# A change to a kernel

A Trainium2 kernel in raw Bass. Each change is traced through the code before it is run; then its result is given, and at the end why.

## The inputs

From the reference program:

~~~python
kernel_name = 'mk_hybrid_d1_jaxref_r8_972ff3'
~~~

The reference program's inputs, by name, type and shape:

~~~text
L0_attn_a_query: float32 [4, 512, 128]
L0_attn_a_W_qkv: float32 [384, 128]
L0_attn_a_b_qkv: float32 [384]
L0_attn_a_W_out: float32 [128, 128]
L0_attn_a_b_out: float32 [128]
L0_attn_a_weight_q: float32 [16, 3, 8]
L0_attn_a_weight_v: float32 [16, 3, 8]
L0_attn_b_Wq: float32 [128, 128]
L0_attn_b_bq: float32 [128]
L0_attn_b_Wk: float32 [128, 128]
L0_attn_b_bk: float32 [128]
L0_attn_b_Wv: float32 [128, 128]
L0_attn_b_bv: float32 [128]
L0_attn_b_Wo: float32 [128, 128]
L0_attn_b_bo: float32 [128]
L0_attn_b_Ws: float32 [16, 128]
L0_attn_b_bs: float32 [16]
L0_ffn_Wg: float32 [128, 8]
L0_ffn_W1: float32 [8, 128, 256]
L0_ffn_W2: float32 [8, 256, 128]
~~~

## The kernel

This version passes the check below. Parts that the changes do not touch are left out, as marked.

~~~python
from contextlib import ExitStack
import concourse.bass as bass
from concourse import mybir
F32 = mybir.dt.float32
F16 = mybir.dt.float16
BF16 = mybir.dt.bfloat16
ALU = mybir.AluOpType
ACT = mybir.ActivationFunctionType
AX_X = mybir.AxisListType.X
P = 128
B, L, D = 4, 512, 128
T = L // P
H, DH = 16, 8
GROUPS, HG = 4, 4
E, HID = 8, 256
HALVES = HID // P
N_GLOBAL = 64
K_TOP = L // 4
ROUNDS = K_TOP // 8
SLOT = 32
# ... lines 21 to 24 left out
TAKEN = -3.0e38
# ... lines 26 to 29 left out
UNITS_Q = HG * (T + 2)
UNITS = HG * T + HG + HG // 2
ROWS = T + 2
LEAD = 8
PT_RING = 8
SCORE_RING = 3
PART = DH + 1
NG = B * GROUPS
class Steps:
    def __init__(self, eng, sem):
        self.eng, self.sem, self.n = eng, sem, 0
    def link(self, ins):
        self.n += 1
        ins.then_inc(self.sem, 1)
        self.eng.wait_ge(self.sem, self.n)
def key_range(t):
    return max(t - 1, 0), min(t + 1, T - 1) + 1
# ... lines 47 to 54 stand in the diff
    return range(scored(g * UNITS + u - 1), scored(g * UNITS + u))
def row_unit(u):
    return min(u // HG, T + 1), u - HG * min(u // HG, T + 1)
def row_of(unit):
# ... lines 59 to 69 stand in the diff
    order += [("norm", NG - 1)] + [("tail", B - 1, k) for k in range(4)]
    uses = {}
    for u in order:
# ... lines 73 to 76 left out
def build(nc, x, w_qv, w_out, haar, haar_inv, chan, rows, w_gate, w1, w2, w_qkv, w_s, w_o,
          ident, band_q, band_k, tri, iota, tie, kshift, out):
    ctx = ExitStack()
    with ctx:
        def sb(name, shape, dt=F32):
            return ctx.enter_context(nc.sbuf_tensor(name, shape, dt))
        def sem(name):
            return ctx.enter_context(nc.semaphore(name))
# ... lines 85 to 88 left out
        CHAN = sb("CHAN", [P, 10])
        ROW = sb("ROW", [P, 5 * D])
# ... lines 91 to 94 left out
        WS = sb("WS", [P, SLOT])
        WO = sb("WO", [P, D])
        IDENT = sb("IDENT", [P, P])
        BANDQ = sb("BANDQ", [P, 3 * P])
        BANDK = sb("BANDK", [P, 2, P], BF16)
# ... lines 100 to 102 left out
        IDB = sb("IDB", [P, P], BF16)
        IDH = sb("IDH", [P, P], F16)
        TRI = sb("TRI", [P, 2, P], BF16)
        IOTA = sb("IOTA", [P, P], BF16)
        TIE = sb("TIE", [P, E, E])
        KSH = sb("KSH", [P, 3])
        WPROD = sb("WPROD", [P, 3])
        BQV = sb("BQV", [P, 2])
        HALF = sb("HALF", [P, T])
        ZERO = sb("ZERO", [P, 1])
        X = sb("X", [P, B * T, D])
        XNT_ALL = sb("XNT_ALL", [P, B * L])
# ... lines 115 to 117 left out
        POS = sb("POS", [P, T, P])
        STAT = {n: sb(f"STAT_{n}", [P, T, 6]) for n in "agct"}
        MV = {n: sb(f"MV_{n}", [P, T, 2]) for n in "agct"}
        VE = {n: sb(f"VE_{n}", [P, T]) for n in "agct"}
        RSTD = {n: sb(f"RSTD_{n}", [P, T]) for n in "agct"}
        XN = {n: sb(f"XN_{n}", [P, T, D]) for n in "agct"}
# ... lines 124 to 130 left out
        GL = sb("GL", [P, T, E])
        GE = sb("GE", [P, T, E])
        GP = sb("GP", [P, T, E])
# ... lines 134 to 141 stand in the diff
        SEL = sb("SEL", [P, T, P], BF16)
        QST = [sb(f"QST{n}", [P, T, H, SLOT], F16) for n in range(2)]
        KST = [sb(f"KST{n}", [P, T, H, SLOT], F16) for n in range(2)]
        V32 = [sb(f"V32{n}", [P, T, H, SLOT]) for n in range(2)]
        VR = sb("VR", [P, T, H, DH])
        V3 = [sb(f"V3{n}", [P, T, H, 3, DH], BF16) for n in range(2)]
        VGZ = [sb(f"VGZ{n}", [P, H, SLOT]) for n in range(2)]
        OH = [sb(f"OH{n}", [P, HG, T, P], BF16) for n in range(2)]
        QT1 = [sb(f"QT1{n}", [P, L], F16) for n in range(2)]
# ... lines 151 to 161 stand in the diff
        SUM2 = sb("SUM2", [P, T * HG, DH])
        AT = sb("AT", [P, T, D])
        ATT = CS
        BANK = [ctx.enter_context(nc.psum_tensor(f"BANK{n}", [P, 512], F32)) for n in range(8)]
        UP_BANK, DOWN_BANK = BANK[0:2], BANK[2:4]
        A_BANK, C_BANK = BANK[4:7], BANK[7]
        OUT_BANK = BANK[0]
        P2_BANK = BANK[1:4]
        P1_BANK = BANK[4:7]
        MISC = BANK[7]
# ... lines 172 to 180 left out
        S = {n: sem(n) for n in names}
        F = [{n: sem(f"ffn{f}_{n}") for n in ("up", "relu", "square", "square_act", "down", "acc")}
# ... lines 183 to 188 left out
        def full(*use):
            return USES[use] + 1
        def free(*use):
            return USES[use]
        def seq(b):
            return slice(b * T, (b + 1) * T)
# ... lines 195 to 201 stand in the diff
        @block.sync
        def _(sp):
            sp.dma_start(X[:, seq(0), :], x[:, seq(0), :]).then_inc(S["x0_in"], 16)
            for dst, src in ((HAAR[:, :], haar), (WQV[:, :], w_qv),
# ... lines 206 to 208 left out
                sp.dma_start(dst, src).then_inc(S["first_in"], 16)
            for b in range(1, B):
                sp.dma_start(X[:, seq(b), :], x[:, seq(b), :]).then_inc(S["x_in"], 16)
            for dst, src in ((W1[:, :, :], w1), (W2[:, :, :, :], w2), (WQKV[:, :], w_qkv),
# ... lines 213 to 215 left out
                sp.dma_start(dst, src).then_inc(S["rest_in"], 16)
            def spread(g, lo, hi, done):
                for i in range(HG):
                    r = slice(32 * i, 32 * i + 32)
# ... lines 220 to 226 stand in the diff
            for b in range(B):
                sp.wait_ge(F[1]["acc"], b * E + E)
                sp.dma_start(out[:, seq(b), :], X[:, seq(b), :]).then_inc(S["stored"], 16)
            sp.wait_ge(S["stored"], 16 * B)
        @block.gpsimd
        def _(pool):
            steps = Steps(pool, S["pool_step"])
            link = steps.link
# ... lines 235 to 238 left out
            def with_bias(b, row):
                bias = ROW[:, row * D:(row + 1) * D].unsqueeze(1).to_broadcast([P, T, D])
                return nc.gpsimd.tensor_tensor(XB[b % 2][:, :, :], X[:, seq(b), :], bias, ALU.add)
# ... lines 242 to 313 left out
            nc.gpsimd.tensor_copy(IDH[:, :], IDENT[:, :]).then_inc(S["consts_ready"], 1)
            pool.wait_ge(S["consts_ready"], 1)
            for b in range(B):
                if b + 1 < B:
                    with_bias(b + 1, 0).then_inc(S["a_xb"], 1)
# ... lines 319 to 322 left out
                if b + 1 < B:
                    rstd("g", b + 1)
                if b + 2 < B:
# ... lines 326 to 354 stand in the diff
                    attended(g - 1)
                if g % GROUPS == 0 and 2 <= b + 1 < B:
                    stacks(b + 1)
                if g % GROUPS == 1 and 2 <= b + 1 < B:
# ... lines 359 to 362 left out
        def _(act):
            def a_step(s, a):
                if s == 0:
                    act.wait_ge(S["a_haar"], a + 1)
                    nc.scalar.copy(HXT[:, :], A_BANK[0][:, :]).then_inc(S["a_haar_s"], 1)
                elif s == 1:
                    for n, dst in enumerate((QS, VS)):
                        act.wait_ge(S["a_qv"], 2 * a + n + 1)
                        src = A_BANK[1 + n][:, :].rearrange("p (t c) -> p t c", t=T)
                        dv = dst[:, :].rearrange("p (t c) -> p t c", t=T)
                        c = BANDS[0][1]
                        nc.scalar.activation(dv[:, :, 0:c], src[:, :, 0:c], ACT.Identity, bias=BQV[:, n:n + 1])
                        nc.scalar.copy(dv[:, :, c:P], src[:, :, c:P]).then_inc(S["a_qv_s"], 1)
                elif s == 2:
                    act.wait_ge(S["a_coef"], a + 1)
                    nc.scalar.copy(CS[:, :], A_BANK[0][:, :]).then_inc(S["a_coef_s"], 1)
                elif s == 5:
                    act.wait_ge(S["g_t"], a + 1)
                    nc.scalar.copy(XNT_ALL[:, cols(a)], A_BANK[2][:, :]).then_inc(S["g_t_s"], 1)
                elif s == 6:
                    act.wait_ge(S["g_sub"], a + 1)
                    nc.scalar.activation(GE[:, :, :], GL[:, :, :], ACT.Exp).then_inc(S["g_exp"], 1)
# ... lines 385 to 391 stand in the diff
                    nc.scalar.activation(ATT[:, :], MISC[:, :], ACT.Copy, scale=1.0 / 3.0).then_inc(S["misc_free"], 1)
                elif k == 2:
                    act.wait_ge(S["misc_full"], full("tail", b, 2))
                    nc.scalar.copy(XNT_ALL[:, cols(b)], MISC[:, :]).then_inc(S["misc_free"], 1)
            def t_exp(b):
                act.wait_ge(S["misc_free"], free("tail", b, 3) + 1)
                nc.scalar.activation(GE[:, :, :], GL[:, :, :], ACT.Exp).then_inc(S["t_exp"], 1)
            def ffn(f, beside):
                s = F[f]
                def hidden(n):
                    for hh in range(HALVES):
                        u = n * HALVES + hh
                        act.wait_ge(s["up"], u + 1)
                        if n >= 2:
                            act.wait_ge(s["square_act" if hh else "square"], n - 1)
                        nc.scalar.activation(RELU[u % 4][:, :], UP_BANK[hh][:, :], ACT.Relu).then_inc(s["relu"], 1)
# ... lines 408 to 416 stand in the diff
                        hidden(n + 1)
                    beside(*divmod(n, E))
            def zero(dst):
                n = dst.shape[1]
                return nc.scalar.copy(dst, ZERO[:, 0:1].to_broadcast([P, n]))
# ... lines 422 to 424 left out
            last.then_inc(S["act_zero1"], 1)
            zero(V32[0][:].rearrange("p t h c -> p (t h c)"))
            act.wait_ge(S["bias_ready"], 1)
            for s in range(7):
                a_step(s, 0)
                if s == 2:
                    zero(V32[1][:].rearrange("p t h c -> p (t h c)"))
                    for vgz in VGZ:
                        zero(vgz[:].rearrange("p h c -> p (h c)"))
# ... lines 434 to 448 stand in the diff
            def local_keys_qk(g):
                if g >= 2:
                    act.wait_ge(KEYS_IN[g % 2], spread_done(g - 2))
                nc.scalar.activation(KALL[g % 2][:, 0:L], MISC16[:, L:2 * L], ACT.Identity, bias=KSH[:, LOCAL:LOCAL + 1])
# ... lines 453 to 458 stand in the diff
            def probability(g, u):
                r, n = row_unit(u)
                u += g * UNITS
# ... lines 462 to 468 left out
            def outputs(g):
                act.wait_ge(S["pv_done"], (g + 1) * ROWS)
                if g:
                    act.wait_ge(S["misc_full"], full("norm", g - 1))
                nc.scalar.copy(OS[:, :], OUT_BANK[:, :]).then_inc(S["out_s"], 1)
            def stack_first_parts(b):
# ... lines 475 to 477 left out
                nc.scalar.copy(QST[b % 2][:, :, :, DH:2 * DH], q)
                nc.scalar.copy(KST[b % 2][:, :, :, 2 * DH:3 * DH], k).then_inc(S["stack_hi"], 1)
            def value_first_parts(b):
                act.wait_ge(S["pv_done"], (b - 1) * GROUPS * ROWS)
# ... lines 482 to 491 stand in the diff
                for u in range(UNITS):
                    probability(g, u)
# ... lines 494 to 523 left out
        def _(dve):
            steps = Steps(dve, S["dve_step"])
            link = steps.link
            def stats(n, b):
                for t in range(T):
                    last = nc.vector.bn_stats(STAT[n][:, t, :], X[:, b * T + t, :])
                link(last)
# ... lines 531 to 540 stand in the diff
                link(nc.vector.reduce_max(GM[:, :], logits, AX_X))
                nc.vector.tensor_tensor(GL[:, :, :], logits, GM[:, :].unsqueeze(2).to_broadcast([P, T, E]),
# ... lines 543 to 562 left out
            def a_step(s, a):
                if s == 1:
                    dve.wait_ge(S["a_qv_s"], 2 * a + 2)
                    q, v, pr = (z[:, :].rearrange("p (t c) -> p t c", t=T) for z in (QS, VS, PR))
                    for lo, hi, w in BANDS:
                        if w is None:
                            last = nc.vector.tensor_tensor(pr[:, :, lo:hi], q[:, :, lo:hi], v[:, :, lo:hi], ALU.mult)
                        else:
                            nc.vector.scalar_tensor_tensor(out=pr[:, :, lo:hi], in0=q[:, :, lo:hi], scalar=WPROD[:, w:w + 1],
                                                           in1=v[:, :, lo:hi], op0=ALU.mult, op1=ALU.mult)
                    last.then_inc(S["a_prod"], 1)
                elif s == 3:
                    dve.wait_ge(S["a_back"], a + 1)
                    dve.wait_ge(S["a_xb"], a + 1)
                    nc.vector.tensor_tensor(X[:, seq(a), :], A_BANK[1][:, :].rearrange("p (t d) -> p t d", t=T),
                                            XB[a % 2][:, :, :], ALU.add).then_inc(S["a_x1"], 1)
                    dve.wait_ge(S["a_x1"], a + 1)
                    stats("g", a)
                elif s == 4:
                    normalize("g", a)
                elif s == 6:
                    dve.wait_ge(S["g_logit"], a + 1)
                    gate_differences(A_BANK[0][:, 0:T * E].rearrange("p (t e) -> p t e", t=T), S["g_sub"])
                elif s == 7:
                    gate("g", a)
            def c_step(s, c):
                if s == 0:
# ... lines 590 to 596 stand in the diff
                    nc.vector.tensor_tensor(QKV[:, c * T + t, :], c_bank(c, t)[:, 0:3 * D], ROW[:, D:4 * D],
                                            ALU.add).then_inc(S["c_stored"], 1)
                elif s == 3 + T:
                    dve.wait_ge(S["c_qkv"], (c + 1) * (T + 1))
                    nc.vector.tensor_tensor(VG[64:128, c, :], c_bank(c, T)[64:128, 0:D], ROW[64:128, 3 * D:4 * D],
                                            ALU.add).then_inc(S["c_stored"], 1)
            def tail(b, k):
                if k == 1:
                    dve.wait_ge(S["misc_full"], full("tail", b, 1))
                    dve.wait_ge(S["t_xb"], b + 1)
                    nc.vector.tensor_tensor(X[:, seq(b), :], MISC[:, :].rearrange("p (t d) -> p t d", t=T), XB[b % 2][:, :, :],
                                            ALU.add).then_inc(S["misc_free"], 1)
# ... lines 609 to 617 left out
            def ffn(f, before, after):
                s = F[f]
                for n in range(B * E):
                    b, e = divmod(n, E)
                    before(b, e)
                    dve.wait_ge(s["down"], n + 1)
                    if e:
                        dve.wait_ge(s["acc"], n)
                    for t in range(T):
                        xt = X[:, b * T + t, :]
                        last = nc.vector.scalar_tensor_tensor(out=xt, in0=DOWN_BANK[n % 2][:, t * P:(t + 1) * P],
                                                              scalar=COMB[:, b * T + t, e:e + 1], in1=xt,
# ... lines 630 to 684 stand in the diff
                    dve.wait_ge(TOP_KEYS_IN[g % 2], spread_done(g - 2))
                nc.vector.tensor_scalar(KALL[g % 2][:, KS0:KW], MISC[:, 0:K_TOP], KSH[:, TOP:TOP + 1], None, ALU.add)
                nc.vector.reduce_sum(VSEL[g % 3][:, :, PART:PART + DH],
                                     MISC[:, K_TOP:K_TOP + HG * 3 * DH].rearrange("p (i s d) -> p i d s", i=HG, s=3),
                                     AX_X).then_inc(S["misc_free"], 1)
# ... lines 690 to 710 left out
            def divide(g):
                dve.wait_ge(S["misc_full"], full("norm", g))
# ... lines 713 to 717 left out
                nc.vector.tensor_tensor(NRM[:, :, :, :], v[:, :, :, 0:DH],
                                        RD[:, :, :].unsqueeze(3).to_broadcast([P, T * HG, 3, DH]),
                                        ALU.mult).then_inc(S["misc_free"], 1)
            def maxima(units):
# ... lines 722 to 736 stand in the diff
                        tail(b, 2)
                    if u == NORM_AT + 1 and g:
# ... lines 739 to 759 left out
        def _(pe):
            mm = nc.tensor.matmul
            def transposes(dst, src):
                for t in range(T):
                    last = nc.tensor.transpose(dst[:, t * P:(t + 1) * P], src[:, t, :], IDENT[:, :])
                return last
# ... lines 766 to 769 left out
            def a_step(s, a):
# ... lines 771 to 776 left out
                elif s == 1:
                    pe.wait_ge(S["a_haar_s"], a + 1)
                    for n in range(2):
                        mm(A_BANK[1 + n][:, :], WQV[:, n * D:(n + 1) * D], HXT[:, :], start=True, stop=True).then_inc(S["a_qv"], 1)
# ... lines 781 to 785 left out
                elif s == 3:
                    pe.wait_ge(S["a_coef_s"], a + 1)
# ... lines 788 to 793 stand in the diff
                    gating(A_BANK[0], a).then_inc(S["g_logit"], 1)
# ... lines 795 to 808 stand in the diff
                        last = mm(c_bank(c, T)[64:128, 0:D], XNT_ALL[:, c * L:c * L + N_GLOBAL], WQKV[:, 2 * D:3 * D],
                                  start=True, stop=True)
                    last.then_inc(S["c_qkv"], 1)
            def tail(b, k):
                pe.wait_ge(S["misc_free"], free("tail", b, k))
                if k == 0:
                    pe.wait_ge(S["att_done"], (b + 1) * GROUPS)
# ... lines 816 to 831 left out
            def transpose_qk(g):
                pe.wait_ge(S["stack"], g // GROUPS + 1)
                pe.wait_ge(S["misc_free"], free("qk", g))
                transpose_stack(MISC16[:, 0:L], QST[g // GROUPS % 2], g)
                transpose_stack(MISC16[:, L:2 * L], KST[g // GROUPS % 2], g).then_inc(S["misc_full"], 1)
            def ffn(f, beside, next_batch):
# ... lines 838 to 848 left out
                for n in range(B * E):
# ... lines 850 to 854 left out
                    pe.wait_ge(s["square"], n + 1)
                    pe.wait_ge(s["square_act"], n + 1)
                    if n >= 2:
# ... lines 858 to 864 stand in the diff
            def keep_busy(bank, n):
# ... lines 866 to 910 stand in the diff
                transpose_stack(MISC16[:, 0:L], QST[g // GROUPS % 2], g).then_inc(S["misc_full"], 1)
            def gather_kv(g):
                pe.wait_ge(S["stack_v"], g // GROUPS + 1)
                if g == 0:
                    pe.wait_ge(S["onehot_dve"], 1)
                else:
                    pe.wait_ge(S["onehot"], g)
                pe.wait_ge(S["misc_free"], free("kv", g))
# ... lines 919 to 927 left out
                last.then_inc(S["misc_full"], 1)
            def p1(g, w):
                i, t = q_unit(w)
                v = g * UNITS_Q + w
                if v >= SCORE_RING:
                    pe.wait_ge(S["max_done"], v - SCORE_RING + 1)
                bank = P1_BANK[v % SCORE_RING]
                q, k = QT1[g % 2], KZ[g % 3][i]
                if t < T:
                    if w == 0:
                        pe.wait_ge(S["misc_free"], free("qk", g) + 1)
                        pe.wait_ge(KEYS_IN[g % 2], spread_done(g))
# ... lines 940 to 946 stand in the diff
                        last = mm(bank[:, s * n:(s + 1) * n], q[:, s * P:(s + 1) * P], k[:, first:first + n], start=True, stop=True)
                last.then_inc(S["p1_done"], 1)
            def p2(g, r, n):
                u = g * UNITS + r * HG + n
                bank = P2_BANK[u % SCORE_RING]
# ... lines 952 to 970 left out
            def pv(g, r):
                count = HG // 2 if r == T + 1 else HG
# ... lines 973 to 992 left out
            def norm(g):
                pe.wait_ge(S["out_s"], g + 1)
                pe.wait_ge(S["misc_free"], free("norm", g))
# ... lines 996 to 1008 stand in the diff
                    if u == 0:
                        pe.wait_ge(S["misc_free"], free("again", g) + 1)
# ... lines 1011 to 1014 left out
                        pv(g, r - 1)
                    elif n == 1 and g:
# ... lines 1017 to 1024 stand in the diff
                        for k in tail_in(g):
                            tail(g // GROUPS - 1, k)
# ... lines 1027 to 1039 left out
def kernel(**inputs):
# ... lines 1041 to 1062 left out
    for level, first in ((3, 0), (3, 16), (2, 32), (1, 64)):
        n, half = 1 << level, 1 << (level - 1)
# ... lines 1065 to 1097 left out
~~~

## The check

Each version is built for the chip and then run in the instruction-level simulator with its race detector on. The run must end, and the outputs must be finite and agree with the reference within bounds. A version can fail by a data race, a semaphore race, a deadlock, NaN or inf, wrong values, a read of memory that it has not written, or a refusal by the build. The simulator fills memory that was never written with NaN and refuses most reads of bytes that still belong to an earlier tile. The race detector takes semaphore waits and drains, with what follows from them, as order. Queue order serves between TensorE's matmuls and transposes, except in the row-tile case below; on another engine it does not order a compute instruction's write after an earlier compute instruction's read, whatever the distance. It also counts as data races, when nothing orders them, two engines on one PSUM bank and 32-partition quadrant, reads included; two matmuls from different row tiles of one tiling mode into one bank and quadrant; and two Pool instructions in which different Q7 cores both read or both write the same 16 partitions, the cores being counted from each operand's start partition. A wait on an engine's compute instruction covers its earlier compute instructions. Most reads of SBUF or PSUM bytes last written under another tensor's name are refused, padding included.

## Change 1, to the kernel above

~~~diff
--- before.py
+++ after.py
@@ -47,8 +47,8 @@
 def q_unit(w):
     if w < HG * T:
         return divmod(w, T)
-    i, t = divmod(w - HG * T, 2)
-    return i, T + t
+    k, i = divmod(w - HG * T, HG)
+    return i, T + 1 - k
 def scored(u):
     return min(NG * UNITS_Q, UNITS_Q + LEAD + (u + 1) * UNITS_Q // UNITS)
 def scored_beside(g, u):
@@ -59,11 +59,22 @@
     g, u = divmod(unit, UNITS)
     return g * ROWS + min(u // HG, T + 1)
 QK_AT, NORM_AT, KV_AT, TAIL_AT, AGAIN_AT = 0, 9, 13, 16, 20
+PAIR = 2
+ROWS_SEL = PAIR * SLOT
+SCORES_AT = (2, 3)
+FIRST_ROUNDS = {(2, 4): 1, (2, 5): 1, (2, 6): 2, (3, 0): 2, (3, 1): 2, (3, 2): 2, (3, 3): 2, (3, 4): 1, (3, 5): 2, (3, 6): 1}
+FIRST_SCORES = {(3, 4): range(0, 3), (3, 5): range(3, 6), (3, 6): range(6, 9), (3, 7): range(9, 12)}
+ZERO_AT = {(0, 3): (1, 0), (0, 4): (1, 1), (0, 7): (1, 2), (1, 0): (1, 3), (1, 3): (2, 0), (1, 4): (2, 1), (1, 7): (2, 2),
+           (2, 0): (2, 3), (2, 4): (0, 0), (2, 6): (0, 1), (2, 7): (0, 2), (3, 0): (0, 3)}
+MORE_ROUNDS = {(g, u) for g in range(5) for u in (6, 12, 18)} | {(5, 1)}
+SEL_GROUP, SEL_AT, POS_AT = 5, 5, 11
 def shared_bank_uses():
     order = [("qk", 0), ("qk", 1), ("kv", 0), ("again", 0), ("kv", 1)]
     for g in range(NG):
         order += [("qk", g + 2)] * (g + 2 < NG)
+        order += [("sel",)] * (g == SEL_GROUP)
         order += [("norm", g - 1)] * (g > 0)
+        order += [("pos",)] * (g == SEL_GROUP)
         order += [("kv", g + 2)] * (g + 2 < NG)
         order += [("tail", g // GROUPS - 1, k) for k in tail_in(g)]
         order += [("again", g + 1)] * (g + 1 < NG)
@@ -134,8 +145,6 @@
         GT = sb("GT", [P, T, E, E])
         GQ = sb("GQ", [P, T, E, E])
         GR = sb("GR", [P, T, E])
-        RELU = [sb(f"RELU{n}", [P, L]) for n in range(4)]
-        HID_T = [sb(f"HID{n}", [P, HALVES, L]) for n in range(2)]
         SC = sb("SC", [P, L])
         SW = sb("SW", [P, L])
         M8 = sb("M8", [P, 8])
@@ -151,11 +160,13 @@
         QT2 = [sb(f"QT2{n}", [P, L], F16) for n in range(2)]
         KALL = [sb(f"KALL{n}", [P, KW], F16) for n in range(2)]
         KZ = [[r[:, :].bitcast(F16) for r in (QS, VS, PR, HXT)],
-              [r[:, :].bitcast(F16) for r in RELU],
-              [HID_T[i // 2][:, i % 2, :].bitcast(F16) for i in range(HG)]]
+              [sb(f"KZB{i}", [P, L])[:, :].bitcast(F16) for i in range(HG)],
+              [sb(f"KZC{i}", [P, L])[:, :].bitcast(F16) for i in range(HG)]]
         VSEL = [sb(f"VSEL{n}", [P, HG, SLOT]) for n in range(3)]
         JUNK = [XN[n][:, :, :].rearrange("p t d -> p (t d)") for n in "ac"]
         PT = [sb(f"PT{n}", [P, L]) for n in range(PT_RING)]
+        RELU = PT[0:4]
+        HID_T = [PT[4:6], PT[6:8]]
         OS = sb("OS", [P, L])
         RD = sb("RD", [P, T * HG, 3])
         NRM = sb("NRM", [P, T * HG, 3, DH])
@@ -195,7 +206,13 @@
         def cols(b, t=None):
             return slice(b * L, (b + 1) * L) if t is None else slice(b * L + t * P, b * L + (t + 1) * P)
         def c_bank(c, t):
-            return C_BANK if c < B - 1 else BANK[t]
+            return C_BANK if c < B - 1 else BANK[3 if t % 2 == 0 else 0]
+        def c_norm(c):
+            return XN["c"] if c < B - 1 else XN["t"]
+        def score_bank(w):
+            return BANK[6] if w == 0 else BANK[1]
+        def sel_columns(w):
+            return slice(w * ROWS_SEL, (w + 1) * ROWS_SEL)
         def heads(x):
             return x.rearrange("p t (h d) -> p t h d", h=H)
         block = ctx.enter_context(nc.Block())
@@ -220,7 +237,7 @@
                     sp.dma_start(KZ[g % 3][i][r, lo:hi], KALL[g % 2][r, lo:hi]).then_inc(done, 16)
             for g in range(NG):
                 sp.wait_ge(S["misc_free"], free("qk", g) + 1)
-                sp.wait_ge(S["heads_zero"], min(g, 2) + 1)
+                sp.wait_ge(S["heads_zero"], 3)
                 spread(g, 0, KS0, KEYS_IN[g % 2])
                 sp.wait_ge(S["misc_free"], free("kv", g) + 1)
                 spread(g, KS0, KW, TOP_KEYS_IN[g % 2])
@@ -326,29 +343,20 @@
                     rstd("a", b + 2)
                 if b >= 2:
                     values(b - 2)
-            pool.wait_ge(S["g_comb"], B)
-            pool.wait_ge(S["a_x1"], B)
-            for i in range(HG):
-                last = nc.gpsimd.memset(KZ[0][i].bitcast(F32), 0.0)
-            last.then_inc(S["heads_zero"], 1)
             rstd("c", B - 1)
-            pool.wait_ge(F[0]["acc"], B * E)
-            pool.wait_ge(S["c_xn"], B)
-            for n in (1, 2):
-                for i in range(HG):
-                    last = nc.gpsimd.memset(KZ[n][i].bitcast(F32), 0.0)
-                last.then_inc(S["heads_zero"], 1)
-            for b in range(2):
-                with_bias(b, 4).then_inc(S["t_xb"], 1)
             pool.wait_ge(S["sel_done"], 1)
             onehot(1)
             onehot(2)
+            for b in range(2):
+                with_bias(b, 4).then_inc(S["t_xb"], 1)
             for g in range(NG):
                 b = g // GROUPS
                 if g % GROUPS == 2 and b:
                     rstd("t", b - 1)
                     if b + 1 < B:
                         with_bias(b + 1, 4).then_inc(S["t_xb"], 1)
+                if g + 3 == PAIR * GROUPS:
+                    pool.wait_ge(S["misc_free"], free("pos") + 1)
                 if g + 3 < NG:
                     onehot(g + 3)
                 if g:
@@ -385,7 +393,14 @@
             def c_step(s, c):
                 if s == 2:
                     act.wait_ge(S["c_t"], c + 1)
-                    nc.scalar.copy(XNT_ALL[:, cols(c)], C_BANK[:, :]).then_inc(S["c_t_s"], 1)
+                    bank = C_BANK if c < B - 1 else BANK[0]
+                    nc.scalar.copy(XNT_ALL[:, cols(c)], bank[:, :]).then_inc(S["c_t_s"], 1)
+            def scores_out(w):
+                act.wait_ge(S["sel_score"], w + 1)
+                if w:
+                    act.wait_ge(S["sel_t"], w)
+                nc.scalar.activation(SC[0:ROWS_SEL, :], score_bank(w)[0:ROWS_SEL, :], ACT.Identity,
+                                     bias=CHAN[0:ROWS_SEL, 8:9]).then_inc(S["sel_score_s"], 1)
             def tail(b, k):
                 if k == 0:
                     act.wait_ge(S["misc_full"], full("tail", b, 0))
@@ -408,9 +423,9 @@
                     if n >= 2:
                         act.wait_ge(s["down"], n - 1)
                     act.wait_ge(s["relu"], u)
-                    nc.scalar.activation(HID_T[n % 2][:, 0, :], RELU[(u - 1) % 4][:, :], ACT.Square).then_inc(s["square"], 1)
+                    nc.scalar.activation(HID_T[n % 2][0][:, :], RELU[(u - 1) % 4][:, :], ACT.Square).then_inc(s["square"], 1)
                     act.wait_ge(s["relu"], u + 1)
-                    nc.scalar.activation(HID_T[n % 2][:, 1, :], RELU[u % 4][:, :], ACT.Square).then_inc(s["square_act"], 1)
+                    nc.scalar.activation(HID_T[n % 2][1][:, :], RELU[u % 4][:, :], ACT.Square).then_inc(s["square_act"], 1)
                 hidden(0)
                 for n in range(B * E):
                     if n + 1 < B * E:
@@ -434,15 +449,6 @@
                     for vsel in VSEL:
                         last = zero(vsel[:].rearrange("p h c -> p (h c)"))
                     last.then_inc(S["act_zero2"], 1)
-            def first_beside(b, e):
-                if b + 1 < B:
-                    a_step(e, b + 1)
-                if b:
-                    c_step(e, b - 1)
-            ffn(0, first_beside)
-            c_step(2, B - 1)
-            act.wait_ge(S["sel_score"], 1)
-            nc.scalar.activation(SC[:, :], BANK[5][:, :], ACT.Identity, bias=CHAN[:, 8:9]).then_inc(S["sel_score_s"], 1)
             def queries_qk(g):
                 act.wait_ge(S["misc_full"], full("qk", g))
                 nc.scalar.copy(QT1[g % 2][:, :], MISC16[:, 0:L])
@@ -453,6 +459,28 @@
             def global_keys_qk(g):
                 nc.scalar.activation(KALL[g % 2][:, KG0:KS0], MISC16[:, L:L + N_GLOBAL], ACT.Identity,
                                      bias=KSH[:, GLOBAL:GLOBAL + 1]).then_inc(S["misc_free"], 1)
+            def first_beside(b, e):
+                if b + 1 < B:
+                    a_step(e, b + 1)
+                if b:
+                    c_step(e, b - 1)
+                if (b, e) == SCORES_AT:
+                    scores_out(0)
+                if (b, e) in ZERO_AT:
+                    n, i = ZERO_AT[b, e]
+                    last = zero(KZ[n][i].bitcast(F32))
+                    if i == HG - 1:
+                        last.then_inc(S["heads_zero"], 1)
+                if (b, e) == (B - 1, 0):
+                    queries_qk(0)
+                    local_keys_qk(0)
+                    global_keys_qk(0)
+            ffn(0, first_beside)
+            queries_qk(1)
+            local_keys_qk(1)
+            global_keys_qk(1)
+            c_step(2, B - 1)
+            scores_out(1)
             def transposed_again(g):
                 act.wait_ge(S["misc_full"], full("again", g))
                 nc.scalar.copy(QT2[g % 2][:, :], MISC16[:, 0:L]).then_inc(S["misc_free"], 1)
@@ -482,10 +510,6 @@
                 v = heads(QKV[:, seq(b), 2 * D:3 * D])
                 nc.scalar.copy(V32[b % 2][:, :, :, 0:DH], v)
                 nc.scalar.copy(V3[b % 2][:, :, :, 0, :], v).then_inc(S["value_hi"], 1)
-            for g in range(2):
-                queries_qk(g)
-                local_keys_qk(g)
-                global_keys_qk(g)
             transposed_again(0)
             for g in range(NG):
                 b = g // GROUPS + 1
@@ -531,10 +555,11 @@
                 for t in range(T):
                     last = nc.vector.bn_aggr(MV[n][:, t, :], STAT[n][:, t, :])
                 last.then_inc(S[n + "_mv"], 1)
-            def normalize(n, b):
+            def normalize(n, b, to=None):
                 dve.wait_ge(S[n + "_rstd"], b + 1)
+                to = to or XN[n]
                 for t in range(T):
-                    last = nc.vector.tensor_scalar(XN[n][:, t, :], X[:, b * T + t, :], MV[n][:, t, 0:1],
+                    last = nc.vector.tensor_scalar(to[:, t, :], X[:, b * T + t, :], MV[n][:, t, 0:1],
                                                    RSTD[n][:, t:t + 1], ALU.subtract, ALU.mult)
                 last.then_inc(S[n + "_xn"], 1)
             def gate_differences(logits, done):
@@ -590,7 +615,7 @@
                     dve.wait_ge(F[0]["acc"], (c + 1) * E)
                     stats("c", c)
                 elif s == 1:
-                    normalize("c", c)
+                    normalize("c", c, c_norm(c))
                 elif 3 <= s < 3 + T:
                     t = s - 3
                     dve.wait_ge(S["c_qkv"], c * (T + 1) + (t + 1))
@@ -630,55 +655,24 @@
                                                               op0=ALU.mult, op1=ALU.add)
                     last.then_inc(s["acc"], 1)
                     after(b, e)
-            dve.wait_ge(S["x0_in"], 16)
-            stats("a", 0)
-            dve.wait_ge(S["first_in"], 16 * 9)
-            nc.vector.tensor_tensor(WPROD[:, :], CHAN[:, 0:3], CHAN[:, 3:6], ALU.mult)
-            nc.vector.tensor_scalar(BQV[:, :], CHAN[:, 6:8], float(8 ** 0.5), None, ALU.mult).then_inc(S["bias_ready"], 1)
-            dve.wait_ge(S["bias_ready"], 1)
-            normalize("a", 0)
-            for s in range(8):
-                a_step(s, 0)
-                if s == 1:
-                    dve.wait_ge(S["x_in"], 16 * (B - 1))
-                    stats("a", 1)
-                    normalize("a", 1)
-            dve.wait_ge(S["g_comb"], 1)
-            def first_before(b, e):
-                if b + 1 < B:
-                    a_step(e, b + 1)
-                    if e == E - 1:
-                        dve.wait_ge(S["g_comb"], b + 2)
-                if b:
-                    c_step(e, b - 1)
-            def first_after(b, e):
-                if b + 2 < B and e == 5:
-                    stats("a", b + 2)
-                if b + 2 < B and e == 6:
-                    normalize("a", b + 2)
-            ffn(0, first_before, first_after)
-            for s in range(2):
-                c_step(s, B - 1)
-            dve.wait_ge(S["sel_score_s"], 1)
-            for n in range(ROUNDS):
-                src = SC if n == 0 else SW
-                link(nc.vector.max(M8[:, :], src[:, :]))
-                link(nc.vector.match_replace(out=SW[:, :], in_to_replace=M8[:, :], in_values=src[:, :], imm_value=TAKEN))
-                if n == 2:
-                    for s in range(3, 4 + T):
-                        c_step(s, B - 1)
-            nc.vector.tensor_scalar(SC[:, :], SW[:, :], TAKEN, None, ALU.is_equal).then_inc(S["sel_mask"], 1)
-            dve.wait_ge(S["sel_t"], 1)
-            nc.vector.tensor_copy(SEL[:, :, :], BANK[1][:, :].rearrange("p (t s) -> p t s", t=T)).then_inc(S["sel_t_s"], 1)
-            dve.wait_ge(S["sel_pos"], 1)
-            nc.vector.tensor_tensor(POS[:, :, :], BANK[2][:, :].rearrange("p (t s) -> p t s", t=T), SEL[:, :, :],
-                                    ALU.mult).then_inc(S["sel_done"], 1)
-            dve.wait_ge(S["sel_done"], 1)
-            dve.wait_ge(S["consts_ready"], 1)
-            for i in range(HG):
-                for t in range(T):
-                    last = nc.vector.tensor_scalar(OH[0][:, i, t, :], IOTA[:, :], POS[:, t, i:i + 1], None, ALU.is_equal)
-            last.then_inc(S["onehot_dve"], 1)
+            taken = [0, 0]
+            def rounds(w, count):
+                sc, sw = SC[0:ROWS_SEL, :], SW[0:ROWS_SEL, :]
+                if taken[w] == 0:
+                    dve.wait_ge(S["sel_score_s"], w + 1)
+                for n in range(taken[w], taken[w] + count):
+                    src = sc if n == 0 else sw
+                    link(nc.vector.max(M8[0:ROWS_SEL, :], src))
+                    link(nc.vector.match_replace(out=sw, in_to_replace=M8[0:ROWS_SEL, :], in_values=src, imm_value=TAKEN))
+                taken[w] += count
+            def mask(w):
+                assert taken[w] == ROUNDS
+                nc.vector.tensor_scalar(SC[0:ROWS_SEL, :], SW[0:ROWS_SEL, :], TAKEN, None, ALU.is_equal).then_inc(S["sel_mask"], 1)
+            def marks(bank):
+                return nc.vector.tensor_copy(SEL[:, :, 0:ROWS_SEL], bank[:, 0:T * ROWS_SEL].rearrange("p (t s) -> p t s", t=T))
+            def places(w, bank):
+                return nc.vector.tensor_tensor(POS[:, :, sel_columns(w)], bank[:, 0:T * ROWS_SEL].rearrange("p (t s) -> p t s", t=T),
+                                               SEL[:, :, 0:ROWS_SEL], ALU.mult)
             def gathered_kv(g):
                 dve.wait_ge(S["misc_full"], full("kv", g))
                 if g >= 2:
@@ -722,15 +716,75 @@
                 for v in units:
                     g, w = divmod(v, UNITS_Q)
                     maximum(g, w)
-            half = HG * T // 2
-            maxima(range(half))
+            dve.wait_ge(S["x0_in"], 16)
+            stats("a", 0)
+            dve.wait_ge(S["first_in"], 16 * 9)
+            nc.vector.tensor_tensor(WPROD[:, :], CHAN[:, 0:3], CHAN[:, 3:6], ALU.mult)
+            nc.vector.tensor_scalar(BQV[:, :], CHAN[:, 6:8], float(8 ** 0.5), None, ALU.mult).then_inc(S["bias_ready"], 1)
+            dve.wait_ge(S["bias_ready"], 1)
+            normalize("a", 0)
+            for s in range(8):
+                a_step(s, 0)
+                if s == 1:
+                    dve.wait_ge(S["x_in"], 16 * (B - 1))
+                    stats("a", 1)
+                    normalize("a", 1)
+            dve.wait_ge(S["g_comb"], 1)
+            def first_before(b, e):
+                if b + 1 < B:
+                    a_step(e, b + 1)
+                    if e == E - 1:
+                        dve.wait_ge(S["g_comb"], b + 2)
+                if b:
+                    c_step(e, b - 1)
+            def first_after(b, e):
+                if b + 2 < B and e == 5:
+                    stats("a", b + 2)
+                if b + 2 < B and e == 6:
+                    normalize("a", b + 2)
+                rounds(0, FIRST_ROUNDS.get((b, e), 0))
+                maxima(FIRST_SCORES.get((b, e), ()))
+                if (b, e) == (B - 1, E - 2):
+                    mask(0)
+            ffn(0, first_before, first_after)
+            c_step(0, B - 1)
+            dve.wait_ge(S["sel_t"], 1)
+            marks(BANK[1]).then_inc(S["sel_t_s"], 1)
+            maxima(range(12, 14))
+            dve.wait_ge(S["sel_pos"], 1)
+            places(0, BANK[2]).then_inc(S["sel_done"], 1)
+            dve.wait_ge(S["sel_done"], 1)
+            dve.wait_ge(S["consts_ready"], 1)
+            for i in range(HG):
+                for t in range(T):
+                    last = nc.vector.tensor_scalar(OH[0][:, i, t, :], IOTA[:, :], POS[:, t, i:i + 1], None, ALU.is_equal)
+            last.then_inc(S["onehot_dve"], 1)
+            c_step(1, B - 1)
+            maxima(range(14, 16))
             gathered_kv(0)
-            maxima(range(half, UNITS_Q + LEAD))
+            maxima(range(16, 18))
+            for s in range(3, 5):
+                c_step(s, B - 1)
+            maxima(range(18, 20))
+            for s in range(5, 4 + T):
+                c_step(s, B - 1)
+            maxima(range(20, UNITS_Q))
             gathered_kv(1)
+            maxima(range(UNITS_Q, UNITS_Q + LEAD))
             for g in range(NG):
                 b = g // GROUPS - 1
                 for u in range(UNITS):
                     maxima(scored_beside(g, u))
+                    if (g, u) in MORE_ROUNDS:
+                        rounds(1, 1)
+                        if taken[1] == ROUNDS:
+                            mask(1)
+                    if (g, u) == (SEL_GROUP, SEL_AT + 1):
+                        dve.wait_ge(S["misc_full"], full("sel"))
+                        marks(MISC).then_inc(S["misc_free"], 1)
+                    if (g, u) == (SEL_GROUP, POS_AT + 1):
+                        dve.wait_ge(S["misc_full"], full("pos"))
+                        places(1, MISC).then_inc(S["misc_free"], 1)
                     if u == 4 and g % GROUPS == 0 and b >= 1:
                         tail(b - 1, 4)
                     if u == 6 and g % GROUPS == 2 and b >= 0:
@@ -788,6 +842,8 @@
                     mm(A_BANK[1][:, :], HINV[:, :], CS[:, :], start=True, stop=True).then_inc(S["a_back"], 1)
                 elif s == 5:
                     pe.wait_ge(S["g_xn"], a + 1)
+                    if a == B - 1:
+                        pe.wait_ge(S["sel_score_s"], 1)
                     transposes(A_BANK[2], XN["g"]).then_inc(S["g_t"], 1)
                 elif s == 6:
                     pe.wait_ge(S["g_t_s"], a + 1)
@@ -795,14 +851,20 @@
             def c_step(s, c):
                 if s == 2:
                     pe.wait_ge(S["c_xn"], c + 1)
-                    pe.wait_ge(S["c_stored"], c * (T + 1))
-                    transposes(C_BANK, XN["c"]).then_inc(S["c_t"], 1)
-                    pe.wait_ge(S["c_t_s"], c + (c == B - 1))
+                    if c == B - 2:
+                        pe.wait_ge(S["misc_free"], free("qk", 0) + 1)
+                    if c < B - 1:
+                        pe.wait_ge(S["c_stored"], c * (T + 1))
+                    else:
+                        pe.wait_ge(F[0]["relu"], B * E * HALVES)
+                    transposes(C_BANK if c < B - 1 else BANK[0], c_norm(c)).then_inc(S["c_t"], 1)
                 elif 3 <= s <= 3 + T:
                     t = s - 3
                     pe.wait_ge(S["c_t_s"], c + 1)
                     if c < B - 1:
                         pe.wait_ge(S["c_stored"], c * (T + 1) + t)
+                    elif t >= 2:
+                        pe.wait_ge(S["c_stored"], c * (T + 1) + t - 1)
                     if t < T:
                         last = mm(c_bank(c, t)[:, 0:3 * D], XNT_ALL[:, cols(c, t)], WQKV[:, :], start=True, stop=True)
                     else:
@@ -858,7 +920,7 @@
                         pe.wait_ge(s["acc"], n - 1)
                     for t in range(T):
                         for hh in range(HALVES):
-                            last = mm(DOWN_BANK[n % 2][:, t * P:(t + 1) * P], HID_T[n % 2][:, hh, t * P:(t + 1) * P],
+                            last = mm(DOWN_BANK[n % 2][:, t * P:(t + 1) * P], HID_T[n % 2][hh][:, t * P:(t + 1) * P],
                                       W2[:, e, hh, :], start=(hh == 0), stop=(hh == HALVES - 1))
                     last.then_inc(s["down"], 1)
                     beside(b, e)
@@ -866,45 +928,6 @@
                 for _ in range(n):
                     mm(bank[:, :], QST[1][:, 0, 0:4, :].rearrange("p h c -> p (h c)"),
                        QST[1][:, 1, :, :].rearrange("p h c -> p (h c)"), start=True, stop=True)
-            pe.wait_ge(S["act_zero1"], 1)
-            keep_busy(DOWN_BANK[1], 8)
-            pe.wait_ge(S["first_in"], 16 * 9)
-            for s in range(7):
-                a_step(s, 0)
-                keep_busy(DOWN_BANK[1], {0: 5, 1: 10, 2: 4, 3: 16, 5: 3}.get(s, 0))
-            pe.wait_ge(S["rest_in"], 160)
-            def first_beside(b, e):
-                if b + 1 < B:
-                    a_step(e, b + 1)
-                if b:
-                    c_step(e, b - 1)
-            def normalized(b):
-                pe.wait_ge(S["g_t_s"], b + 1)
-            ffn(0, first_beside, normalized)
-            c_step(2, B - 1)
-            for s in range(B):
-                last = mm(BANK[5][SLOT * s:SLOT * (s + 1), :], WS[:, :], XNT_ALL[:, cols(s)], start=True, stop=True)
-            last.then_inc(S["sel_score"], 1)
-            pe.wait_ge(F[0]["acc"], B * E)
-            for s in range(3, 4 + T):
-                c_step(s, B - 1)
-            pe.wait_ge(S["consts_ready"], 1)
-            for g in range(2):
-                transpose_qk(g)
-            for _ in range(160):
-                mm(P1_BANK[2][:, 0:2 * P], IDB[:, :], BANDK[:, :, :].rearrange("p s i -> p (s i)"), start=True, stop=True)
-            pe.wait_ge(S["sel_mask"], 1)
-            pe.wait_ge(S["c_stored"], B * (T + 1))
-            for t in range(T):
-                last = nc.tensor.transpose(BANK[1][:, t * P:(t + 1) * P], SC[:, t * P:(t + 1) * P], IDENT[:, :])
-            last.then_inc(S["sel_t"], 1)
-            pe.wait_ge(S["sel_t_s"], 1)
-            pe.wait_ge(S["consts_ready"], 1)
-            for t in range(T):
-                for s in range(t + 1):
-                    last = mm(BANK[2][:, t * P:(t + 1) * P], TRI[:, 0 if s == t else 1, :], SEL[:, s, :],
-                              start=(s == 0), stop=(s == t))
-            last.then_inc(S["sel_pos"], 1)
             def transpose_again(g):
                 pe.wait_ge(S["max_done"], (g + 1) * UNITS_Q)
                 pe.wait_ge(S["misc_free"], free("again", g))
@@ -940,7 +963,7 @@
                     lo, hi = key_range(t)
                     last = mm(bank[:, 0:(hi - lo) * P], q[:, t * P:(t + 1) * P], k[:, lo * P:hi * P], start=True, stop=True)
                 else:
-                    if w == HG * T:
+                    if w == HG * T + HG:
                         pe.wait_ge(TOP_KEYS_IN[g % 2], spread_done(g))
                     first, n = (KS0, K_TOP) if t == T else (KG0, N_GLOBAL)
                     for s in range(T):
@@ -996,13 +1019,80 @@
                 for t in range(T):
                     last = nc.tensor.transpose(MISC[:, t * P:(t + 1) * P], OS[:, t * P:(t + 1) * P], IDENT[:, :])
                 last.then_inc(S["misc_full"], 1)
+            def sel_scores(w):
+                for s in range(PAIR):
+                    last = mm(score_bank(w)[SLOT * s:SLOT * (s + 1), :], WS[:, :], XNT_ALL[:, cols(PAIR * w + s)], start=True, stop=True)
+                last.then_inc(S["sel_score"], 1)
+            def sel_marks(bank):
+                for t in range(T):
+                    last = nc.tensor.transpose(bank[:, t * ROWS_SEL:(t + 1) * ROWS_SEL], SC[0:ROWS_SEL, t * P:(t + 1) * P],
+                                               IDENT[0:ROWS_SEL, 0:ROWS_SEL])
+                return last
+            def sel_places(bank):
+                for t in range(T):
+                    for s in range(t + 1):
+                        last = mm(bank[:, t * ROWS_SEL:(t + 1) * ROWS_SEL], TRI[:, 0 if s == t else 1, :], SEL[:, s, 0:ROWS_SEL],
+                                  start=(s == 0), stop=(s == t))
+                return last
+            pe.wait_ge(S["act_zero1"], 1)
+            keep_busy(DOWN_BANK[1], 8)
+            pe.wait_ge(S["first_in"], 16 * 9)
+            for s in range(7):
+                a_step(s, 0)
+                keep_busy(DOWN_BANK[1], {0: 5, 1: 10, 2: 4, 3: 16, 5: 3}.get(s, 0))
+            pe.wait_ge(S["rest_in"], 160)
+            def first_beside(b, e):
+                if b + 1 < B:
+                    a_step(e, b + 1)
+                if b:
+                    c_step(e, b - 1)
+                if (b, e) == SCORES_AT:
+                    pe.wait_ge(S["c_t_s"], PAIR)
+                    pe.wait_ge(S["a_qv_s"], 2 * B)
+                    sel_scores(0)
+                if (b, e) == (B - 1, 0):
+                    pe.wait_ge(S["c_stored"], (B - 2) * (T + 1))
+                    transpose_qk(0)
+                if (b, e) in FIRST_SCORES:
+                    if b == B - 1:
+                        pe.wait_ge(S["g_sub"], B)
+                    for w in FIRST_SCORES[b, e]:
+                        p1(0, w)
+            def normalized(b):
+                pe.wait_ge(S["g_t_s"], b + 1)
+            ffn(0, first_beside, normalized)
+            pe.wait_ge(S["c_stored"], (B - 1) * (T + 1))
+            transpose_qk(1)
+            pe.wait_ge(S["sel_mask"], 1)
+            pe.wait_ge(F[0]["relu"], B * E * HALVES)
+            sel_marks(BANK[1]).then_inc(S["sel_t"], 1)
+            for w in range(12, 14):
+                p1(0, w)
+            pe.wait_ge(S["sel_t_s"], 1)
+            pe.wait_ge(S["consts_ready"], 1)
+            pe.wait_ge(F[0]["acc"], B * E)
+            sel_places(BANK[2]).then_inc(S["sel_pos"], 1)
+            for w in range(14, 16):
+                p1(0, w)
             gather_kv(0)
-            for w in range(UNITS_Q):
+            c_step(2, B - 1)
+            for w in range(16, 19):
+                p1(0, w)
+            for s in range(3, 5):
+                c_step(s, B - 1)
+            p1(0, 19)
+            for s in range(5, 4 + T):
+                c_step(s, B - 1)
+            sel_scores(1)
+            for w in range(20, UNITS_Q):
                 p1(0, w)
             transpose_again(0)
             for w in range(LEAD):
                 p1(1, w)
             gather_kv(1)
+            pe.wait_ge(S["sel_score_s"], 2)
+            pe.wait_ge(S["sel_done"], 1)
+            pe.wait_ge(S["c_stored"], B * (T + 1))
             for g in range(NG):
                 for u in range(UNITS):
                     r, n = row_unit(u)
@@ -1017,8 +1107,15 @@
                         pv(g - 1, T + 1)
                     if u == QK_AT and g + 2 < NG:
                         transpose_qk(g + 2)
+                    if (g, u) == (SEL_GROUP, SEL_AT):
+                        pe.wait_ge(S["sel_mask"], 2)
+                        pe.wait_ge(S["misc_free"], free("sel"))
+                        sel_marks(MISC).then_inc(S["misc_full"], 1)
                     if u == NORM_AT and g:
                         norm(g - 1)
+                    if (g, u) == (SEL_GROUP, POS_AT):
+                        pe.wait_ge(S["misc_free"], free("pos"))
+                        sel_places(MISC).then_inc(S["misc_full"], 1)
                     if u == KV_AT and g + 2 < NG:
                         gather_kv(g + 2)
                     if u == TAIL_AT:
~~~

### Trace

**Step 1. The hunks in order.**
- `q_unit`: units 16..23 of a group now give t=5 (global) for 16..19, then t=4 (top) for 20..23.
- New schedule tables and MISC uses `("sel",)` and `("pos",)`, both at g=5.
- RELU and HID_T become aliases of PT[0..7]; KZ[1] and KZ[2] get own buffers.
- `c_bank(3,t)` becomes BANK[3]/BANK[0]; `c_norm(3)` is XN["t"]; scores go to BANK[6] (w=0) or BANK[1] (w=1).
- SP waits `heads_zero` 3. Pool loses the memsets and gains a `pos` wait.
- ACT gains the zeroing, early `queries_qk(0)` and `scores_out`.
- DVE: selection in two halves of 64 rows; maxima split into pieces between other work.
- PE: scores, transposes and p1 move into ffn(0); the code between ffn(0) and the main loop is reordered.

**Step 2. Aliases PT / RELU / HID_T.** Can a probability overwrite PT while ffn(0) still reads it? `down` matmuls read PT[4..7] on PE, and later p2 matmuls follow on the same queue. An ACT write that waits for such a p2 is therefore ordered. Lines 462 to 468, with that wait, are left out.

**Step 3. Zeroing KZ.** KZ[0] is QS, VS, PR, HXT, last used by a=3 at b=2. QS is zeroed at (2,4), VS at (2,6), PR at (2,7), HXT at (3,0). ACT has passed `a_coef` 4 in a_step(2,3). The coefficient matmuls follow the products if the left-out PE lines wait for `a_prod`. HXT's readers finished with `a_qv` 8. `heads_zero` rises at (1,0), (2,0) and (3,0), reaching 3 before `queries_qk(0)` on ACT. SP then passes.

**Step 4. Early use of MISC.** MISC and C_BANK are BANK[7]. At (3,0) PE waits `c_stored` 10, so c=0 and c=1 are evacuated, then fills for qk 0. At (3,2) `c == B - 2` waits `misc_free` 1, after ACT's reads. Before `transpose_qk(1)` it waits `c_stored` 15. Closed on both sides.

**Step 5. First half of the selection.** BANK[6] at (2,3): the last reader was ACT's copy to VS, covered by `a_qv_s` 8. The transposes of a=3 then wait `sel_score_s` 1. Rounds: 1+1+2+2+2+2+2+1+2+1 = 16, equal to ROUNDS, so the assert in `mask(0)` holds at (3,6). The transposes take SC[0:64, 128 columns] with a 64×64 identity into [128,64], which fits.

For the second half, ACT overwrites SC after `sel_t` 1. Rounds: 5·3+1 = 16, ending at (5,1). DVE's new write of SW follows mask(0)'s read through `sel_mask`, `sel_t` and `sel_score_s` 2.

**Step 6. p1 inside ffn(0).** P1_BANK is BANK[4:7]. The wait `g_sub` 4 covers DVE's reads of BANK[4] and BANK[5]; `g_t_s` 4 covers BANK[6]. p1(0,3) at (3,5) needs max_done 1, and DVE makes 0..2 after (3,4). p1(0,11) at (3,7) needs 9, made after (3,6). JUNK includes XN["c"]. Its transposes for c=2 precede the p1 whose completion the maxima presumably wait for, and c=3 uses XN["t"].

**Step 7. Banks after ffn(0).** BANK[1] and BANK[0] wait `relu` 64; BANK[2] and BANK[3] wait `acc` 32. In c=3, t=2 waits `c_stored` 16, t=3 waits 17, t=4 waits 18. Each is the previous user of the same bank. Before p2, PE waits `sel_score_s` 2, `sel_done` 1 and `c_stored` 20.

**Step 8. PE against DVE after ffn(0), up to 23.** PE: marks, p1 12–13, places, p1 14–15, gather_kv(0), transposes, p1 16–18, c_step 3–4, p1 19, c_step 5–7, scores, p1 20–23. DVE: marks, maxima 12–13, places, one-hot, c_step 1, maxima 14–15, gathered_kv(0), maxima 16–17, c_step 3–4, maxima 18–19, c_step 5–7, maxima 20–23. p1 18 needs max_done 16 and p1 19 needs 17. Both are met by DVE work that precedes any wait on those PE instructions. p1 20 waits for the top keys, freed by gathered_kv(0). No cycle so far; max_done reaches 24.

**Step 9. The next pair.** PE continues:

`transpose_again(0)`, `for w in range(LEAD): p1(1, w)`, `gather_kv(1)`.

DVE continues:

`maxima(range(20, UNITS_Q))`, `gathered_kv(1)`, `maxima(range(UNITS_Q, UNITS_Q + LEAD))`.

Before the change, DVE took all maxima to 31 before `gathered_kv(1)`. Does the ring of three let eight p1 units be issued without maxima? p1(1,w) has v=24+w and waits `max_done` ≥ v−3+1:
- v=24 needs 22, met
- v=25 needs 23, met
- v=26 needs 24, met
- v=27 needs 25

The value 25 requires the maximum of unit 24. That stands on DVE after `gathered_kv(1)`, whose first line is `dve.wait_ge(S["misc_full"], full("kv", 1))`. The order list is qk 0, qk 1, kv 0, again 0, kv 1, so the wait is for 5. PE has made four fills; the fifth is the last line of `gather_kv(1)`, queued behind p1(1,3) to p1(1,7).

Could another engine raise either count? The kv fill is PE's `last.then_inc(S["misc_full"], 1)`. The maxima are DVE's, one per unit, as `transpose_again`'s wait for `(g + 1) * UNITS_Q` shows. PE waits for DVE and DVE for PE, with 25 and 5 never reached. ACT and SP then stop behind them.

**Step 10. Remaining places.** At g=5 the PE order is qk (u=0), sel (5), norm (9), pos (11), kv (13), which matches the order list. Pool's wait for `pos` precedes only onehot(8), needed at g=6. These lie beyond the stop.

**Step 11. Weighing.** No unordered access was found before p1(1,3). The cycle of step 9 depends on no timing: a ring of 3 against LEAD 8, with the gather behind on PE and ahead on DVE. The run is expected to stop there, with `max_done` at 24 and `misc_full` at 4.

Verdict before the run: it deadlocks (chance of passing: 3 in 100).

### Result

The version deadlocked.

~~~text
DeadlockException: Deadlock detected!
simulate(): machine quiescent with 42 timeline(s) still parked — deadlock:
  core 0 I-2877: parked on SemWait { wait: SyncWait { sync_type: semaphore, id: 136, ant_name: Some("sel_score_s"), wait_mode: sem_ge_imm, wait_value: Some(1), wait_reg: None }, receive_overhead_ns: 11 }
  core 0 I-304: parked on SemWait { wait: SyncWait { sync_type: semaphore, id: 119, ant_name: Some("g_mv"), wait_mode: sem_ge_imm, wait_value: Some(2), wait_reg: None }, receive_overhead_ns: 35 }
  core 0 I-5198: parked on SemWait { wait: SyncWait { sync_type: semaphore, id: 113, ant_name: Some("a_prod"), wait_mode: sem_ge_imm, wait_value: Some(2), wait_reg: None }, receive_overhead_ns: 29 }
[cut]
~~~

## Trying a fix

The message shows waits for `sel_score_s` 1, `g_mv` 2 and `a_prod` 2; it is cut. `first_after` calls `rounds(0, FIRST_ROUNDS.get((b, e), 0))` after every unit, and `if taken[w] == 0` waits even for count 0. DVE thus parks after (0,0), before `a_step(1, 1)` can raise `a_prod` to 2 or `stats("g", 1)` lead to `g_mv` 2. The score needs `SCORES_AT` (2,3) on PE, which stands likely at `a_prod`; Pool stands likely at `g_mv`. The wait must belong to the first real round, so the test takes `count` in. Step 9's cycle lies behind it: p1 unit 27 needs `max_done` 25, queued on DVE behind `gathered_kv(1)`. DVE's former order is restored, which leaves PE alone.

~~~diff
--- before.py
+++ after.py
@@ -659,5 +659,5 @@
             def rounds(w, count):
                 sc, sw = SC[0:ROWS_SEL, :], SW[0:ROWS_SEL, :]
-                if taken[w] == 0:
+                if count and taken[w] == 0:
                     dve.wait_ge(S["sel_score_s"], w + 1)
                 for n in range(taken[w], taken[w] + count):
@@ -769,7 +769,6 @@
             for s in range(5, 4 + T):
                 c_step(s, B - 1)
-            maxima(range(20, UNITS_Q))
+            maxima(range(20, UNITS_Q + LEAD))
             gathered_kv(1)
-            maxima(range(UNITS_Q, UNITS_Q + LEAD))
             for g in range(NG):
                 b = g // GROUPS - 1
~~~

The first wait moves to (2,4), after PE's scores at (2,3), so units before it pass. The maxima up to 31 then precede `gathered_kv(1)`, and `gather_kv(1)` follows p1(1,7) on PE, as in the passing version. No count or space changes. The risk is a race that the early stop hid: the shared PT buffers, the zeroing of KZ, the new bank uses, or a left-out line that relies on the old unit order. Chance of passing: 77 in 100.

The patched version deadlocked.

~~~text
DeadlockException: Deadlock detected!
simulate(): machine quiescent with 40 timeline(s) still parked — deadlock:
  core 0 I-153: parked on SemWait { wait: SyncWait { sync_type: semaphore, id: 159, ant_name: Some("misc_free"), wait_mode: sem_ge_imm, wait_value: Some(26), wait_reg: None }, receive_overhead_ns: 0 }
  core 0 I-1603: parked on SemWait { wait: SyncWait { sync_type: semaphore, id: 160, ant_name: Some("p2_done"), wait_mode: sem_ge_imm, wait_value: Some(117), wait_reg: None }, receive_overhead_ns: 4 }
  core 0 I-3970: parked on SemWait { wait: SyncWait { sync_type: semaphore, id: 156, ant_name: Some("p1_done"), wait_mode: sem_ge_imm, wait_value: Some(159), wait_reg: None }, receive_overhead_ns: 11 }
[cut]
~~~

### A second try, on top of the first

The first cause was right, and both old stops are gone: the run now reaches group 5. A third fault shows. `p2_done` 117 is unit 116, so ACT stands at (5,6). `p1_done` 159 is score unit 158, DVE's share beside (5,6). `misc_free` 26, likely SP's wait for ("qk", 7), equals `free("sel")` if group 4 holds one tail. PE then stands at (5, `SEL_AT`) = (5,5), for ACT has not emptied qk 7; it likely does so only behind `probability(5, 6)`, which needs PE's next unit. The old order first asked for that buffer at `NORM_AT` 9. So sel must follow norm, which DVE frees at 10, and both fills must be freed before `KV_AT` 13: sel at 11, pos at 12, each read by DVE beside the same unit.

~~~diff
--- before.py
+++ after.py
@@ -68,11 +68,11 @@
            (2, 0): (2, 3), (2, 4): (0, 0), (2, 6): (0, 1), (2, 7): (0, 2), (3, 0): (0, 3)}
 MORE_ROUNDS = {(g, u) for g in range(5) for u in (6, 12, 18)} | {(5, 1)}
-SEL_GROUP, SEL_AT, POS_AT = 5, 5, 11
+SEL_GROUP, SEL_AT, POS_AT = 5, 11, 12
 def shared_bank_uses():
     order = [("qk", 0), ("qk", 1), ("kv", 0), ("again", 0), ("kv", 1)]
     for g in range(NG):
         order += [("qk", g + 2)] * (g + 2 < NG)
+        order += [("norm", g - 1)] * (g > 0)
         order += [("sel",)] * (g == SEL_GROUP)
-        order += [("norm", g - 1)] * (g > 0)
         order += [("pos",)] * (g == SEL_GROUP)
         order += [("kv", g + 2)] * (g + 2 < NG)
@@ -779,8 +779,8 @@
                         if taken[1] == ROUNDS:
                             mask(1)
-                    if (g, u) == (SEL_GROUP, SEL_AT + 1):
+                    if (g, u) == (SEL_GROUP, SEL_AT):
                         dve.wait_ge(S["misc_full"], full("sel"))
                         marks(MISC).then_inc(S["misc_free"], 1)
-                    if (g, u) == (SEL_GROUP, POS_AT + 1):
+                    if (g, u) == (SEL_GROUP, POS_AT):
                         dve.wait_ge(S["misc_full"], full("pos"))
                         places(1, MISC).then_inc(S["misc_free"], 1)
~~~

The order becomes qk 0, norm 9, sel 11, pos 12, kv 13, as in the list. DVE frees norm at 10, sel at 11 and pos at 12, each one unit before PE's next fill, and needs for sel and pos only PE's work of the same unit. Pool's one-hot 8 is due at (6,13). Counts stay equal. Left-out DVE work beside units 11 and 12, or a race that the stop still hides, remains the risk. Chance of passing: 80 in 100.

The patched version passed the check.

The run confirms that the two patches together end every stop (not run on a chip). The patch cures; it gives up the earlier `gathered_kv(1)` and delays PE's fills from units 5 and 11 to 11 and 12. No run tested the `gathered_kv(1)` swap alone. "So sel must follow norm" is false: a place before norm serves if ACT has emptied qk 7 by then. Where ACT does so is a guess at left-out lines.

## Why change 1 failed

A helper called with no work may emit a wait only if the awaited increment needs no later work of the waiting engine. Here it does: DVE waits after (0,0) for scores that need its own later units, so the wait belongs behind the test for work. Before the change one unconditional wait stood after ffn(0) and its scores, and all maxima up to 31 preceded `gathered_kv(1)`.

The later fault has its own rule. MISC is one buffer, so a fill stops PE until the previous user has been emptied. That emptying may not stand, on its own engine, behind a wait for work that PE issues only after the fill. Before the change no fill stood between qk and norm in a group.

These rules come from the code, with the Trainium skill's big-picture page: engines run separate streams ordered only by semaphores. Its page on debugging hangs names unsatisfiable waits as a cause, so a chip would hang too (not run).

The trace in hindsight. The outcome was right by a wrong cause; the reported stop was missed. Step 9 decided the forecast. Its cycle is real in the code, but the run of the failing version never gets there, and the patched version does not have it.

Step 8's "No cycle so far" is false: DVE already waits at (0,0). Step 11's "The run is expected to stop there, with `max_done` at 24 and `misc_full` at 4" is false: both are 0 at the stop.

Step 5 counted the 16 rounds rightly but never tested the call with count 0. Step 10 matched PE's fills with the order list, which is needed but not enough: it did not ask whether ACT could empty qk 7 while PE waited at unit 5. Its "precedes only onehot(8)" is false: `attended(g - 1)` also stands behind that wait on Pool. Step 2 rested on left-out lines; steps 8 and 9 rested partly on the unprinted body of `maximum`.

To carry over. When a helper that emits a semaphore wait is called on every trip with a table's default of zero, trace the first trip: check whether the wait is emitted with no work, and whether the awaited increment needs later work of the waiting engine. Ask the second question too of each new fill of a shared buffer.
